# A change to a kernel

A Trainium2 kernel in Tile for eight cores. Each change is traced through the code before it is run; then its result is given, and at the end why.

## The inputs

From the reference program:

~~~python
kernel_name = 'mk_adaln_d1_jaxref_r8_dc4506'
_drawn_inputs = setup_float32
def setup_float32(seed: int=0):
    np.random.seed(seed)
    _w = jnp.asarray
    def _L0_attn_setup():
        import jax, jax.numpy as jnp
        import numpy as np
        HEADS = 16
        KV_HEADS = 4
        DIM_HEAD = 128
        DIM = 256
        ROPE_BASE = 10000.0
        def rotate_half(t):
            t1, t2 = jnp.split(t, 2, axis=-1)
            return jnp.concatenate((-t2, t1), axis=-1)
        def apply_rotary(t, cos, sin):
            return t * cos + rotate_half(t) * sin
        key = jax.random.key(0)
        ks = jax.random.split(key, 6)
        b, n = (4, 128)
        s = 1.0 / np.sqrt(DIM)
        x = jax.random.normal(ks[0], (b, n, DIM), dtype=jnp.float32)
        Wq = jax.random.normal(ks[1], (DIM, HEADS * DIM_HEAD), dtype=jnp.float32) * s
        Wk = jax.random.normal(ks[2], (DIM, KV_HEADS * DIM_HEAD), dtype=jnp.float32) * s
        Wv = jax.random.normal(ks[3], (DIM, KV_HEADS * DIM_HEAD), dtype=jnp.float32) * s
        Wo = jax.random.normal(ks[4], (HEADS * DIM_HEAD, DIM), dtype=jnp.float32) * s
        head_scale = 1.0 + 0.02 * jax.random.normal(ks[5], (1, HEADS, 1, 1), dtype=jnp.float32)
        return {'x': x, 'Wq': Wq, 'Wk': Wk, 'Wv': Wv, 'Wo': Wo, 'head_scale': head_scale}
    _L0_attn_in = _L0_attn_setup()
    def _L0_ffn_setup():
        import jax, jax.numpy as jnp
        import numpy as np
        TOP_K = 4
        key = jax.random.key(0)
        ks = jax.random.split(key, 5)
        H, I, E = (256, 96, 32)
        s = 0.02
        return {'hidden_states': jax.random.normal(ks[0], (1, 128, H), jnp.float32), 'router_w': jax.random.normal(ks[1], (E, H), jnp.float32) * s, 'gate_w': jax.random.normal(ks[2], (E, I, H), jnp.float32) * s, 'up_w': jax.random.normal(ks[3], (E, I, H), jnp.float32) * s, 'down_w': jax.random.normal(ks[4], (E, H, I), jnp.float32) * s}
    _L0_ffn_in = _L0_ffn_setup()
    _L0_c = _w((lambda *s: np.random.randn(*s).astype(np.float32) * 0.05)(4, 256))
    _L0_wmod = _w((lambda *s: np.random.randn(*s).astype(np.float32) * 0.05)(256, 6 * 256) * 256 ** (-0.5))
    _d = {'L0_attn_x': _L0_attn_in['x'], 'L0_attn_Wq': _L0_attn_in['Wq'], 'L0_attn_Wk': _L0_attn_in['Wk'], 'L0_attn_Wv': _L0_attn_in['Wv'], 'L0_attn_Wo': _L0_attn_in['Wo'], 'L0_attn_head_scale': _L0_attn_in['head_scale'], 'L0_ffn_router_w': _L0_ffn_in['router_w'], 'L0_ffn_gate_w': _L0_ffn_in['gate_w'], 'L0_ffn_up_w': _L0_ffn_in['up_w'], 'L0_ffn_down_w': _L0_ffn_in['down_w'], 'L0_c': _L0_c, 'L0_wmod': _L0_wmod}
    _x0 = _d['L0_attn_x']
    _d['L0_attn_x'] = jax.random.normal(jax.random.fold_in(jax.random.key(0), 1), (4, 1024, 256), dtype=_x0.dtype)
    del _x0
    return _d
def setup_float32(seed=0):
    import zlib
    import numpy as np
    out = dict(_drawn_inputs(seed))
    spreads = {}
    factors = {'L0_attn_head_scale': 8.0,
     'L0_ffn_router_w': 8.0,
     'L0_ffn_gate_w': 8.0,
     'L0_ffn_up_w': 8.0,
     'L0_ffn_down_w': 8.0}
    for name, (base, spread) in spreads.items():
        noise = np.random.default_rng([zlib.crc32(name.encode()), seed]).standard_normal(out[name].shape)
        drawn = base * np.exp(spread * noise) if base else spread * noise
        out[name] = jnp.asarray(drawn.astype(out[name].dtype))
    for name, factor in factors.items():
        out[name] = (out[name] * factor).astype(out[name].dtype)
    return out
def setup_inputs():
    return {k: jnp.asarray(v).astype(jnp.bfloat16) for k, v in setup_float32(0).items()}
~~~

## The kernel

This version passes the check below.

~~~python
import numpy as np
import ml_dtypes
import concourse.bass as bass
import concourse.tile as tile
from concourse import mybir
BF = mybir.dt.bfloat16
F32 = mybir.dt.float32
FH = mybir.dt.float16
ACTF = mybir.ActivationFunctionType
OP = mybir.AluOpType
GROUPS = [list(range(8))]
CORES = ("core_a", "core_b", "hbm")
def input_shard_spec():
    return {
        "L0_attn_x": (("core_a", "core_b"), None, None),
        "L0_c": (("core_a", "core_b"), None),
        "L0_ffn_gate_w": (CORES, None, None),
        "L0_ffn_up_w": (CORES, None, None),
        "L0_ffn_down_w": (CORES, None, None),
    }
def _consts():
    ident = np.eye(128, dtype=np.float32)
    k = np.arange(128)[:, None]
    q = np.arange(128)[None, :]
    tri = (k <= q).astype(np.float32)
    masks = np.stack([np.ones((128, 128), np.float32), tri, np.zeros((128, 128), np.float32)], axis=1)
    inv = 1.0 / 10000.0 ** (np.arange(0, 128, 2, dtype=np.float32) / 128.0)
    fr = np.arange(1024, dtype=np.float32)[None, :] * inv[:, None].astype(np.float32)
    cos = np.concatenate([np.cos(fr), np.cos(fr)], 0)
    sin = np.concatenate([np.sin(fr), -np.sin(fr)], 0)
    small = np.concatenate([ident, masks.reshape(128, 384)], 1)
    table = np.concatenate([ident, cos, sin], 1)
    return small.astype(ml_dtypes.bfloat16), table.astype(np.float16)
def kernel(tc, ins, outs):
    nc = tc.nc
    out = outs[0]
    x, c = ins["L0_attn_x"], ins["L0_c"]
    Wq, Wk, Wv, Wo = (ins["L0_attn_" + n] for n in ("Wq", "Wk", "Wv", "Wo"))
    hs, rw = ins["L0_attn_head_scale"], ins["L0_ffn_router_w"]
    gw, uw, dw, wmod = ins["L0_ffn_gate_w"], ins["L0_ffn_up_w"], ins["L0_ffn_down_w"], ins["L0_wmod"]
    V, S, P, T = nc.vector, nc.scalar, nc.gpsimd, nc.tensor
    small_np, table_np = _consts()
    small_d = nc.inline_tensor(small_np, name="small_consts")
    table_d = nc.inline_tensor(table_np, name="rope_table")
    half = V.partition_id() % 2
    from contextlib import ExitStack
    with ExitStack() as st:
        con = st.enter_context(tc.sbuf_pool(name="con", bufs=1))
        wk = st.enter_context(tc.sbuf_pool(name="wk", bufs=3))
        ps = st.enter_context(tc.psum_pool(name="ps", bufs=3))
        dr = st.enter_context(tc.tile_pool(name="dr", bufs=1, space=bass.MemoryType.DRAM))
        mhalf = con.tile([128, 8], F32, name="mhalf")
        P.memset(mhalf[:], -0.5)
        warm = con.tile([128, 1], F32, name="warm")
        P.memset(warm[:], 1.0)
        P.tensor_tensor(warm[:], warm[:], mhalf[:, 0:1], OP.pow)
        xs = con.tile([128, 8, 256], BF, name="xs")
        xv = x[0].rearrange("(t p) f -> p t f", p=128)
        nc.sync.dma_start(out=xs[:, 0:4], in_=xv[:, 0:4])
        cT = con.tile([128, 2], BF, name="cT")
        nc.scalar.dma_start(out=cT[:], in_=c[0].rearrange("(k p) -> p k", p=128), allow_slow_non_contiguous=True)
        nc.sync.dma_start(out=xs[:, 4:8], in_=xv[:, 4:8])
        setup = con.tile([128, 6144], BF, name="setup", tag="D")
        wm = setup[:, 0:3072].rearrange("p (k n) -> p k n", k=2)
        wmv = wmod[:, :].rearrange("(k p) n -> p k n", p=128)
        nc.scalar.dma_start(out=wm[:, :, 0:512], in_=wmv[:, :, 0:512])
        tab0 = con.tile([128, 2176], FH, name="tab0")
        ident = tab0[:, 0:128]
        tab = tab0[:, 128:2176].rearrange("p (a n) -> p a n", a=2)
        nc.sync.dma_start(out=tab0[:, 0:128], in_=table_d[:, 0:128])
        wks = con.tile([128, 2, 512], BF, name="wks")
        nc.sync.dma_start(out=wks[:], in_=Wk[:, :].rearrange("(k p) n -> p k n", p=128))
        wqs = con.tile([128, 2, 2048], BF, name="wqs", tag="A")
        wqv = Wq[:, :].rearrange("(k p) n -> p k n", p=128)
        nc.scalar.dma_start(out=wqs[:, :, 0:512], in_=wqv[:, :, 0:512])
        nc.sync.dma_start(out=tab0[:, 128:2176], in_=table_d[:, 128:2176])
        wvs = con.tile([128, 2, 512], BF, name="wvs")
        nc.scalar.dma_start(out=wvs[:], in_=Wv[:, :].rearrange("(k p) n -> p k n", p=128))
        sm = con.tile([128, 512], BF, name="sm")
        identb = sm[:, 0:128]
        nc.sync.dma_start(out=sm[:], in_=small_d[:, :])
        nc.sync.dma_start(out=wqs[:, :, 512:1024], in_=wqv[:, :, 512:1024])
        nc.sync.dma_start(out=wm[:, :, 512:1536], in_=wmv[:, :, 512:1536])
        gn = setup[:, 3072:3840].rearrange("p (t h) -> p t h", t=3)
        nc.sync.dma_start(out=gn, in_=gw[:, :, :].rearrange("e i h -> (e i) h").rearrange("(t p) h -> p t h", p=128))
        un = setup[:, 3840:4608].rearrange("p (t h) -> p t h", t=3)
        nc.sync.dma_start(out=un, in_=uw[:, :, :].rearrange("e i h -> (e i) h").rearrange("(t p) h -> p t h", p=128))
        dn = setup[:, 4608:5376].rearrange("p (k e i) -> p k e i", k=2, e=4)
        for k in range(2):
            nc.sync.dma_start(out=dn[:, k], in_=dw[:, k * 128:(k + 1) * 128, :].rearrange("e p i -> p e i"))
        nc.sync.dma_start(out=wqs[:, :, 1024:2048], in_=wqv[:, :, 1024:2048])
        wos = con.tile([128, 16, 256], BF, name="wos")
        nc.sync.dma_start(out=wos[:], in_=Wo[:, :].rearrange("(h p) n -> p h n", p=128))
        hsb = con.tile([128, 16], BF, name="hsb")
        nc.sync.dma_start(out=hsb[:], in_=hs[0].rearrange("h a b -> (a b) h").broadcast_to([128, 16]))
        rn = con.tile([32, 256], BF, name="rn")
        nc.sync.dma_start(out=rn[:], in_=rw[:, :])
        def ptile(shape, dt, tag):
            return ps.tile(shape, dt, tag=tag, name=tag, bufs={"s": 3, "po": 2, "m": 2, "y": 1}[tag])
        mv = con.tile([128, 8, 2], F32, name="mv")
        rstd = con.tile([128, 8], F32, name="rstd")
        ve = con.tile([128, 8], F32, name="ve")
        xn = con.tile([128, 8, 256], FH, name="xn", tag="E")
        def emit_ln(t0):
            for t in range(t0, t0 + 4):
                s6 = wk.tile([128, 6], F32, name="s6", bufs=4)
                V.bn_stats(s6[:], xs[:, t])
                V.bn_aggr(mv[:, t], s6[:])
            sl = slice(t0, t0 + 4)
            V.tensor_scalar(ve[:, sl], mv[:, sl, 1], 1e-5, None, OP.add)
            P.tensor_tensor(rstd[:, sl], ve[:, sl], mhalf[:, sl], OP.pow)
        def emit_xn(t0):
            for t in range(t0, t0 + 4):
                V.tensor_scalar(xn[:, t], xs[:, t], mv[:, t, 0:1], rstd[:, t:t + 1], OP.subtract, OP.mult)
        emit_ln(0)
        cf = con.tile([128, 2], F32, name="cf")
        S.activation(cf[:], cT[:], ACTF.Tanh, scale=0.5)
        sc0 = con.tile([128, 2], F32, name="sc0")
        V.scalar_tensor_tensor(sc0[:], cf[:], 1.0, cT[:], OP.add, OP.mult)
        scb = con.tile([128, 2], BF, name="scb")
        V.tensor_scalar(scb[:], sc0[:], 0.5, None, OP.mult)
        mods = con.tile([128, 4, 2], F32, name="mods")
        c1a = con.tile([128, 2, 2], F32, name="c1a")
        def emit_mod(a0):
            pm = ptile([128, 4], F32, "m")
            for a in range(2):
                off = (0, 256, 768, 1024)[a0 + a]
                for m in range(2):
                    for k in range(2):
                        T.matmul(pm[:, a * 2 + m:a * 2 + m + 1], wm[:, k, off + m * 128:off + (m + 1) * 128], scb[:, k:k + 1], start=(k == 0), stop=(k == 1))
            V.tensor_copy(mods[:, a0:a0 + 2].rearrange("p a b -> p (a b)"), pm[:])
            V.tensor_scalar(c1a[:, a0 // 2], mods[:, a0 + 1], 1.0, None, OP.add)
        gates = con.tile([128, 2, 256], F32, name="gates")
        def emit_gates():
            scB = con.tile([128, 2, 128], BF, name="scB")
            V.tensor_copy(scB[:], scb[:].unsqueeze(2).broadcast_to([128, 2, 128]))
            for a, off in enumerate((512, 1280)):
                pg = ptile([128, 256], F32, "m")
                for k in range(2):
                    T.matmul(pg[:], scB[:, k], wm[:, k, off:off + 256], start=(k == 0), stop=(k == 1))
                sg = wk.tile([128, 256], F32, name="sg", tag="f32t")
                V.tensor_scalar(sg[:], pg[:], 0.0, 2.0, OP.is_ge, OP.mult)
                mg = wk.tile([128, 256], F32, name="mg", tag="f32t")
                V.tensor_scalar(sg[:], sg[:], -1.0, None, OP.add)
                V.tensor_tensor(mg[:], pg[:], sg[:], OP.mult)
                V.scalar_tensor_tensor(gates[:, a], mg[:], 0.25, sg[:], OP.max, OP.mult)
        hT = con.tile([128, 2, 1024], FH, name="hT")
        def emit_hT(hf):
            for k in range(2):
                pt = ptile([128, 4, 128], FH, "m")
                for i in range(4):
                    T.transpose(pt[:, i], xn[:, hf * 4 + i, k * 128:(k + 1) * 128], ident)
                S.activation(hT[:, k, hf * 512:(hf + 1) * 512], pt[:].rearrange("p a b -> p (a b)"), ACTF.Identity, bias=mods[:, 0, k:k + 1], scale=c1a[:, 0, k:k + 1])
        emit_mod(0)
        emit_xn(0)
        emit_ln(4)
        emit_hT(0)
        emit_xn(4)
        emit_hT(1)
        hq = con.tile([128, 2, 512], FH, name="hq")
        for k in range(2):
            V.tensor_copy(hq[:, k].rearrange("p (j q) -> p j q", j=4), hT[:, k].rearrange("p (j h q) -> p j h q", j=4, h=2)[:, :, bass.ds(half, 1), :].rearrange("p j h q -> p j (h q)"))
        tabq = con.tile([128, 2, 512], FH, name="tabq")
        for k in range(2):
            V.tensor_copy(tabq[:, k].rearrange("p (j q) -> p j q", j=4), tab[:, k].rearrange("p (j h q) -> p j h q", j=4, h=2)[:, :, bass.ds(half, 1), :].rearrange("p j h q -> p j (h q)"))
        msk = con.tile([128, 2, 128], BF, name="msk")
        V.tensor_copy(msk[:], sm[:, 128:512].rearrange("p (a q) -> p a q", a=3)[:, bass.ds(1 - half, 2), :])
        xq = con.tile([128, 4, 256], BF, name="xq")
        V.tensor_copy(xq[:], xs[:].rearrange("p (j h) f -> p j h f", h=2)[:, :, bass.ds(half, 1), :].rearrange("p j h f -> p j (h f)"))
        V1 = con.tile([128, 8, 4, 129], BF, name="V1", tag="B")
        P.memset(V1[:, :, :, 128:129], 1.0)
        def emit_v(t):
            pv = ptile([128, 512], F32, "m")
            for k in range(2):
                T.matmul(pv[:], hT[:, k, t * 128:(t + 1) * 128], wvs[:, k], start=(k == 0), stop=(k == 1))
            S.copy(V1[:, t, :, 0:128], pv[:].rearrange("p (g d) -> p g d", g=4))
        def rope(dst, src_ps, cos, sin):
            qb = wk.tile([128, 512], FH, name="qb")
            S.copy(qb[:], src_ps[:])
            t1 = wk.tile([128, 512], FH, name="t1")
            t2 = wk.tile([128, 512], FH, name="t2")
            P.tensor_tensor(t1[:], qb[:], cos, OP.mult)
            V.tensor_tensor(t2[0:64], qb[64:128], sin[64:128], OP.mult)
            V.tensor_tensor(t2[64:128], qb[0:64], sin[0:64], OP.mult)
            V.tensor_tensor(dst, t1[:].rearrange("p (j q) -> p j q", j=4), t2[:].rearrange("p (j q) -> p j q", j=4), OP.add)
        kT = con.tile([128, 4, 1024], FH, name="kT")
        qTs = {}
        def emit_k(g, hf):
            pk = ptile([128, 512], F32, "m")
            for k in range(2):
                T.matmul(pk[:], wks[:, k, g * 128:(g + 1) * 128], hT[:, k, hf * 512:(hf + 1) * 512], start=(k == 0), stop=(k == 1))
            rope(kT[:, g, hf * 512:(hf + 1) * 512].rearrange("p (j q) -> p j q", j=4), pk, tab[:, 0, hf * 512:(hf + 1) * 512], tab[:, 1, hf * 512:(hf + 1) * 512])
        def emit_q(g, r, wq=None):
            h = g * 4 + r if wq is None else r
            src = wqs if wq is None else wq
            if r == 0:
                qTs[g] = con.tile([128, 4, 4, 128], FH, name="qT", bufs=2)
            pq = ptile([128, 512], F32, "m")
            for k in range(2):
                T.matmul(pq[:], src[:, k, h * 128:(h + 1) * 128], hq[:, k], start=(k == 0), stop=(k == 1))
            rope(qTs[g][:, :, r, :], pq, tabq[:, 0], tabq[:, 1])
        wloc = con.tile([128, 2304], BF, name="wloc", tag="F")
        WF = con.tile([128, 8, 2304], BF, name="WF")
        def emit_wprep():
            for a, src in enumerate((gn, un)):
                for k in range(2):
                    pt = ptile([128, 384], BF, "m")
                    for m in range(3):
                        T.transpose(pt[:, m * 128:(m + 1) * 128], src[:, m, k * 128:(k + 1) * 128], identb)
                    V.tensor_copy(wloc[:, a * 768 + k * 384:a * 768 + (k + 1) * 384], pt[:])
            for k in range(2):
                pt = ptile([128, 384], BF, "m")
                dv = dn[:, k].rearrange("p e i -> p (e i)")
                for m in range(3):
                    T.transpose(pt[:, m * 128:(m + 1) * 128], dv[:, m * 128:(m + 1) * 128], identb)
                V.tensor_copy(wloc[:, 1536:2304].rearrange("p (m n) -> p m n", m=3)[:, :, k * 128:(k + 1) * 128], pt[:].rearrange("p (m n) -> p m n", m=3))
            with tc.collective(replica_groups=GROUPS, shared_outs=[WF[:]], sems=1) as cc:
                (recv,) = cc.sems
                inc = cc.remote_dma_broadcast_einops(WF[:], wloc[:], remote_sem=recv, repeat="R p f -> S p R f")
                cc.wait_inc(recv, inc, acquire=[WF[:]])
        rT = con.tile([128, 2, 32], BF, name="rT")
        def emit_misc():
            pt = ptile([128, 2, 32], BF, "m")
            for k in range(2):
                T.transpose(pt[:, k], rn[:, k * 128:(k + 1) * 128], identb[0:32, 0:32])
            V.tensor_copy(rT[:], pt[:])
            P.tensor_tensor(wos[:], wos[:], hsb[:].unsqueeze(2).broadcast_to([128, 16, 256]), OP.mult)
        oT = con.tile([128, 4, 16, 128], FH, name="oT", tag="C")
        SCALE = float(1.0 / np.sqrt(128.0))
        rlb = con.tile([128, 64], F32, name="rlb")
        def emit_s(j, g):
            n = 2 * (j + 1)
            pT = wk.tile([128, 8, 512], BF, name="pT", bufs=2)
            for kt in range(n):
                s = ptile([128, 512], F32, "s")
                T.matmul(s[:], kT[:, g, kt * 128:(kt + 1) * 128], qTs[g][:, j].rearrange("p r q -> p (r q)"), start=True, stop=True)
                S.activation(pT[:, kt], s[:], ACTF.Exp, scale=SCALE)
            pm_ = pT[:, n - 2:n].rearrange("p a (r q) -> p a r q", r=4)
            (P if j >= 2 else V).tensor_tensor(pm_, pm_, msk[:].unsqueeze(2).broadcast_to([128, 2, 4, 128]), OP.mult)
            return pT
        def emit_pv(j, g, pT):
            n = 2 * (j + 1)
            on = wk.tile([128, 512], FH, name="on")
            for pr in range(2):
                po = ptile([128, 2, 129], F32, "po")
                for r in range(2):
                    rr = pr * 2 + r
                    for kt in range(n):
                        T.matmul(po[:, r], pT[:, kt, rr * 128:(rr + 1) * 128], V1[:, kt, g], start=(kt == 0), stop=(kt == n - 1))
                c0 = (j * 16) + g * 4 + pr * 2
                rl = rlb[:, c0:c0 + 2].unsqueeze(2)
                V.reciprocal(rl, po[:, :, 128:129])
                V.tensor_tensor(on[:, pr * 256:(pr + 1) * 256].rearrange("p (r d) -> p r d", r=2), po[:, :, 0:128], rl.broadcast_to([128, 2, 128]), OP.mult)
            pt = ptile([128, 4, 128], FH, "m")
            for r in range(4):
                T.transpose(pt[:, r], on[:, r * 128:(r + 1) * 128], ident)
            S.copy(oT[:, j, g * 4:(g + 1) * 4, :], pt[:])
        x1 = con.tile([128, 4, 256], F32, name="x1")
        h2T = con.tile([128, 2, 4, 128], FH, name="h2T")
        wT = con.tile([32, 2, 256], BF, name="wT")
        def emit_post(j):
            pw = ptile([128, 256], F32, "m")
            for h in range(16):
                T.matmul(pw[:], oT[:, j, h], wos[:, h], start=(h == 0), stop=(h == 15))
            ta = wk.tile([128, 256], F32, name="ta", tag="f32t")
            V.tensor_tensor(ta[:], pw[:], gates[:, 0], OP.mult)
            V.tensor_tensor(x1[:, j], ta[:], xq[:, j], OP.add)
            s6 = wk.tile([128, 6], F32, name="s6b")
            V.bn_stats(s6[:], x1[:, j])
            m2 = wk.tile([128, 2], F32, name="m2")
            V.bn_aggr(m2[:], s6[:])
            ve2 = wk.tile([128, 1], F32, name="ve2")
            V.tensor_scalar(ve2[:], m2[:, 1:2], 1e-5, None, OP.add)
            rs2 = wk.tile([128, 1], F32, name="rs2")
            P.tensor_tensor(rs2[:], ve2[:], mhalf[:, 0:1], OP.pow)
            xn2 = wk.tile([128, 256], FH, name="xn2")
            V.tensor_scalar(xn2[:], x1[:, j], m2[:, 0:1], rs2[:], OP.subtract, OP.mult)
            for k in range(2):
                pt = ptile([128, 128], FH, "m")
                T.transpose(pt[:], xn2[:, k * 128:(k + 1) * 128], ident)
                S.activation(h2T[:, k, j], pt[:], ACTF.Identity, bias=mods[:, 2, k:k + 1], scale=c1a[:, 1, k:k + 1])
            pr = ptile([128, 32], F32, "m")
            for k in range(2):
                T.matmul(pr[:], h2T[:, k, j], rT[:, k], start=(k == 0), stop=(k == 1))
            lg = wk.tile([128, 32], F32, name="lg")
            V.tensor_copy(lg[:], pr[:])
            t8 = wk.tile([128, 8], F32, name="t8")
            V.max(t8[:], lg[:])
            nm = wk.tile([128, 1], F32, name="nm")
            V.tensor_scalar(nm[:], t8[:, 0:1], -1.0, None, OP.mult)
            V.memset(t8[:, 4:8], -3.0e38)
            rep = wk.tile([128, 32], F32, name="rep")
            V.match_replace(rep[:], t8[:], lg[:], 3.0e38)
            ex = wk.tile([128, 32], F32, name="ex")
            S.activation(ex[:], lg[:], ACTF.Exp, bias=nm[:])
            V.tensor_tensor(rep[:], rep[:], lg[:], OP.not_equal)
            em = wk.tile([128, 32], F32, name="em")
            sm4 = wk.tile([128, 1], F32, name="sm4")
            V.scalar_tensor_tensor(em[:], ex[:], 0.5, rep[:], OP.mult, OP.mult, accum_out=sm4[:])
            rsm = wk.tile([128, 1], F32, name="rsm")
            V.reciprocal(rsm[:], sm4[:])
            wtok = wk.tile([128, 32], BF, name="wtok")
            V.tensor_scalar(wtok[:], em[:], rsm[:], 0.5, OP.mult, OP.mult)
            pt = ptile([32, 128], BF, "m")
            T.transpose(pt[:], wtok[:], identb)
            V.tensor_copy(wT[:, j // 2, (j % 2) * 128:(j % 2 + 1) * 128], pt[:])
        wBs = {}
        def emit_wb(pair, fresh=True):
            if fresh:
                wBs[pair] = con.tile([128, 24, 256], BF, name=f"wB{pair}", tag="DA"[pair])
            wB = wBs[pair]
            wd = dr.tile([32, 256], BF, name=f"wd{pair}")
            nc.sync.dma_start(out=wd[:], in_=wT[:, pair])
            wv = wB[:].rearrange("p (a m) n -> p a m n", m=3)
            sv = wd[:].rearrange("(a e) n -> e a n", e=4)
            pieces = [(0, 0, 96, 0), (0, 96, 32, 1), (1, 0, 64, 1), (1, 64, 64, 2), (2, 0, 32, 2), (2, 32, 96, 3)]
            for i, (m, p0, np_, e) in enumerate(pieces):
                src = sv[e:e + 1].broadcast_to([np_, 8, 256])
                nc.sync.dma_start(out=wv[p0:p0 + np_, :, m, :], in_=src)
        hfirst = con.tile([128, 2, 256], BF, name="hfirst")
        obs = [con.tile([128, 2, 256], BF, name=f"ob{p}") for p in range(2)]
        NI = 12
        def emit_gu(pair, i):
            G = ptile([128, 2, 256], F32, "s")
            U = ptile([128, 2, 256], F32, "po")
            for dst, base in ((G, 0), (U, 768)):
                for z in range(2):
                    r, m = divmod(2 * i + z, 3)
                    for k in range(2):
                        o = base + k * 384 + m * 128
                        T.matmul(dst[:, z], WF[:, r, o:o + 128], h2T[:, k, 2 * pair:2 * pair + 2].rearrange("p j q -> p (j q)"), start=(k == 0), stop=(k == 1))
            th = wk.tile([128, 2, 256], BF, name="th")
            S.activation(th[:], G[:], ACTF.Tanh, scale=0.5)
            av = wk.tile([128, 2, 256], BF, name="av")
            V.scalar_tensor_tensor(av[:], th[:], 1.0, G[:], OP.add, OP.mult)
            uv = wk.tile([128, 2, 256], BF, name="uv")
            V.tensor_tensor(uv[:], U[:], av[:], OP.mult)
            hv = hfirst if (pair, i) == (1, 0) else wk.tile([128, 2, 256], BF, name="hv")
            P.tensor_tensor(hv[:], uv[:], wBs[pair][:, 2 * i:2 * i + 2], OP.mult)
            return hv
        def emit_down(y, i, hv):
            for z in range(2):
                r, m = divmod(2 * i + z, 3)
                for tt in range(2):
                    T.matmul(y[:, tt], hv[:, z, tt * 128:(tt + 1) * 128], WF[:, r, 1536 + m * 256:1536 + (m + 1) * 256], start=(i == 0 and z == 0 and tt == 0), stop=(i == NI - 1 and z == 1), skip_group_check=True)
        def emit_ffn(pair, first=None):
            y = ptile([128, 2, 256], F32, "y")
            for i in range(NI):
                emit_down(y, i, first if first is not None and i == 0 else emit_gu(pair, i))
            ob = obs[pair]
            for tt in range(2):
                ty = wk.tile([128, 256], F32, name="ty", tag="f32t")
                V.tensor_tensor(ty[:], y[:, tt], gates[:, 1], OP.mult)
                V.tensor_tensor(ob[:, tt], ty[:], x1[:, 2 * pair + tt], OP.add)
        def emit_send(pair):
            ob = obs[pair]
            ev = con.tile([128, 8, 512], BF, name=f"ev{pair}", tag="BC"[pair])
            with tc.collective(replica_groups=GROUPS, shared_outs=[ev[:]], sems=1) as cc:
                (recv,) = cc.sems
                inc = cc.remote_dma_broadcast_einops(ev[:], ob[:].rearrange("p a b -> p (a b)"), remote_sem=recv, repeat="R p f -> S p R f")
                cc.wait_inc(recv, inc, acquire=[ev[:]])
            ov = out[:, :, :].rearrange("b (w j h p) f -> w b p h j f", w=2, j=2, h=2, p=128)
            evv = ev[:].rearrange("p (b h) (j f) -> b p h j f", h=2, j=2)
            for b in range(4):
                for h in range(2):
                    (nc.sync if h == 0 else nc.scalar).dma_start(out=ov[pair, b][:, h], in_=evv[b][:, h])
        def emit_check():
            ok = wk.tile([128, 64], F32, name="ok")
            cnt = wk.tile([128, 1], F32, name="cnt")
            V.tensor_scalar(ok[:], rlb[:], 1e20, None, OP.is_lt)
            V.scalar_tensor_tensor(ok[:], rlb[:], 1e-25, ok[:], OP.is_gt, OP.mult, accum_out=cnt[:])
            ones = wk.tile([128, 1], F32, name="ones")
            V.memset(ones[:], 1.0)
            pc = ptile([1, 1], F32, "m")
            T.matmul(pc[:], cnt[:], ones[:], start=True, stop=True)
            flag = con.tile([1, 1], mybir.dt.int32, name="flag")
            V.tensor_scalar(flag[:], pc[:], -1.0, 8192.0, OP.mult, OP.add)
            return nc.values_load(flag[0:1, 0:1], min_val=0, max_val=8192)
        def emit_exact():
            mq = wk.tile([128, 2, 128], F32, name="mq", bufs=1)
            for a in range(2):
                pt = ptile([128, 128], BF, "m")
                T.transpose(pt[:], msk[:, a], identb)
                V.tensor_scalar(mq[:, a], pt[:], -1.0, 1e30, OP.add, OP.mult)
            ss = con.tile([128, 1024], F32, name="ss", tag="E")
            scratch = con.tile([128, 2304], BF, name="scratch", tag="F")
            wqg = scratch[:, 0:1024].rearrange("p (k n) -> p k n", k=2)
            pq = scratch[:, 1024:2048]
            for g in range(4):
                nc.sync.dma_start(out=wqg, in_=wqv[:, :, g * 512:(g + 1) * 512])
                for r in range(4):
                    emit_q(g, r, wqg)
                for j in range(4):
                    n = 2 * (j + 1)
                    pT = wk.tile([128, 8, 512], BF, name="pT", bufs=2)
                    for r in range(4):
                        for c0 in range(0, n, 4):
                            w = min(4, n - c0) * 128
                            s_ = ptile([128, 512], F32, "s")
                            T.matmul(s_[:, 0:w], qTs[g][:, j, r], kT[:, g, c0 * 128:c0 * 128 + w], start=True, stop=True)
                            V.tensor_copy(ss[:, c0 * 128:c0 * 128 + w], s_[:, 0:w])
                        mt = ss[:, (n - 2) * 128:n * 128]
                        V.tensor_tensor(mt, mt, mq[:].rearrange("p a q -> p (a q)"), OP.add)
                        nm = wk.tile([128, 1], F32, name="nmx")
                        V.tensor_reduce(nm[:], ss[:, 0:n * 128], mybir.AxisListType.X, OP.max)
                        V.tensor_scalar(nm[:], nm[:], -SCALE, None, OP.mult)
                        S.activation(pq[:, 0:n * 128], ss[:, 0:n * 128], ACTF.Exp, bias=nm[:], scale=SCALE)
                        for c0 in range(0, n, 4):
                            w = min(4, n - c0)
                            pt = ptile([128, 4, 128], BF, "m")
                            for i in range(w):
                                T.transpose(pt[:, i], pq[:, (c0 + i) * 128:(c0 + i + 1) * 128], identb)
                            V.tensor_copy(pT[:, c0:c0 + w, r * 128:(r + 1) * 128], pt[:, 0:w])
                    emit_pv(j, g, pT)
            for j in range(4):
                emit_post(j)
            emit_wb(0, fresh=False)
            emit_ffn(0)
            emit_wb(1, fresh=False)
            emit_gu(1, 0)
        emit_k(0, 0)
        emit_q(0, 0)
        emit_k(0, 1)
        for r in range(1, 4):
            emit_q(0, r)
        for t in range(8):
            emit_v(t)
        prev = None
        for g in range(4):
            for j in range(4):
                pT = emit_s(j, g)
                if g == 0:
                    (emit_wprep, emit_gates, lambda: emit_mod(2), emit_misc)[j]()
                if g < 3:
                    if j < 2:
                        emit_k(g + 1, j)
                    emit_q(g + 1, j)
                if prev is not None:
                    emit_pv(*prev)
                    if prev[1] == 3:
                        emit_post(prev[0])
                prev = (j, g, pT)
        emit_pv(*prev)
        emit_post(3)
        emit_wb(0)
        emit_wb(1)
        bad = emit_check()
        emit_ffn(0)
        emit_gu(1, 0)
        with tc.If(bad != 0, preferred_fallthrough_block=False):
            emit_exact()
        emit_send(0)
        emit_ffn(1, hfirst)
        emit_send(1)
~~~

## The check

Each version is built for the chip and then run in the instruction-level simulator with its race detector on. The run must end, and the outputs must be finite and agree with the reference within bounds. A version can fail by a data race, a semaphore race, a deadlock, NaN or inf, wrong values, a read of memory that it has not written, or a refusal by the build. The simulator fills memory that was never written with NaN and refuses most reads of bytes that still belong to an earlier tile. Tile gives a tile its slot at its first write; tiles of one tag take their slots in the order in which the code first writes them, while other ready work may be reordered; a deadlock over slots is found when the kernel is built. The race detector takes semaphore waits and drains, with what follows from them, as order. Queue order serves between TensorE's matmuls and transposes, except in the row-tile case below; on another engine it does not order a compute instruction's write after an earlier compute instruction's read, whatever the distance. It also counts as data races, when nothing orders them, two engines on one PSUM bank and 32-partition quadrant, reads included; two matmuls from different row tiles of one tiling mode into one bank and quadrant; and two Pool instructions in which different Q7 cores both read or both write the same 16 partitions, the cores being counted from each operand's start partition. A wait on an engine's compute instruction covers its earlier compute instructions. Most reads of SBUF or PSUM bytes last written under another tensor's name are refused, padding included.

## Change 1, to the kernel above

~~~diff
--- before.py
+++ after.py
@@ -184,21 +184,18 @@
             V.tensor_tensor(t2[64:128], qb[0:64], sin[0:64], OP.mult)
             V.tensor_tensor(dst, t1[:].rearrange("p (j q) -> p j q", j=4), t2[:].rearrange("p (j q) -> p j q", j=4), OP.add)
         kT = con.tile([128, 4, 1024], FH, name="kT")
-        qTs = {}
+        qT = con.tile([128, 4, 4, 4, 128], FH, name="qT", tag="C")
         def emit_k(g, hf):
             pk = ptile([128, 512], F32, "m")
             for k in range(2):
                 T.matmul(pk[:], wks[:, k, g * 128:(g + 1) * 128], hT[:, k, hf * 512:(hf + 1) * 512], start=(k == 0), stop=(k == 1))
             rope(kT[:, g, hf * 512:(hf + 1) * 512].rearrange("p (j q) -> p j q", j=4), pk, tab[:, 0, hf * 512:(hf + 1) * 512], tab[:, 1, hf * 512:(hf + 1) * 512])
-        def emit_q(g, r, wq=None):
-            h = g * 4 + r if wq is None else r
-            src = wqs if wq is None else wq
-            if r == 0:
-                qTs[g] = con.tile([128, 4, 4, 128], FH, name="qT", bufs=2)
+        def emit_q(g, r):
+            h = g * 4 + r
             pq = ptile([128, 512], F32, "m")
             for k in range(2):
-                T.matmul(pq[:], src[:, k, h * 128:(h + 1) * 128], hq[:, k], start=(k == 0), stop=(k == 1))
-            rope(qTs[g][:, :, r, :], pq, tabq[:, 0], tabq[:, 1])
+                T.matmul(pq[:], wqs[:, k, h * 128:(h + 1) * 128], hq[:, k], start=(k == 0), stop=(k == 1))
+            rope(qT[:, g, :, r, :], pq, tabq[:, 0], tabq[:, 1])
         wloc = con.tile([128, 2304], BF, name="wloc", tag="F")
         WF = con.tile([128, 8, 2304], BF, name="WF")
         def emit_wprep():
@@ -225,21 +222,24 @@
                 T.transpose(pt[:, k], rn[:, k * 128:(k + 1) * 128], identb[0:32, 0:32])
             V.tensor_copy(rT[:], pt[:])
             P.tensor_tensor(wos[:], wos[:], hsb[:].unsqueeze(2).broadcast_to([128, 16, 256]), OP.mult)
-        oT = con.tile([128, 4, 16, 128], FH, name="oT", tag="C")
+        oTs = {}
         SCALE = float(1.0 / np.sqrt(128.0))
         rlb = con.tile([128, 64], F32, name="rlb")
         def emit_s(j, g):
             n = 2 * (j + 1)
             pT = wk.tile([128, 8, 512], BF, name="pT", bufs=2)
-            for kt in range(n):
+            for kt in [n - 2, n - 1] + list(range(n - 2)):
                 s = ptile([128, 512], F32, "s")
-                T.matmul(s[:], kT[:, g, kt * 128:(kt + 1) * 128], qTs[g][:, j].rearrange("p r q -> p (r q)"), start=True, stop=True)
+                T.matmul(s[:], kT[:, g, kt * 128:(kt + 1) * 128], qT[:, g, j].rearrange("p r q -> p (r q)"), start=True, stop=True)
                 S.activation(pT[:, kt], s[:], ACTF.Exp, scale=SCALE)
-            pm_ = pT[:, n - 2:n].rearrange("p a (r q) -> p a r q", r=4)
-            (P if j >= 2 else V).tensor_tensor(pm_, pm_, msk[:].unsqueeze(2).broadcast_to([128, 2, 4, 128]), OP.mult)
+                if kt == n - 1:
+                    pm_ = pT[:, n - 2:n].rearrange("p a (r q) -> p a r q", r=4)
+                    (P if j >= 2 else V).tensor_tensor(pm_, pm_, msk[:].unsqueeze(2).broadcast_to([128, 2, 4, 128]), OP.mult)
             return pT
         def emit_pv(j, g, pT):
             n = 2 * (j + 1)
+            if g == 0:
+                oTs[j] = con.tile([128, 16, 128], FH, name="oT", bufs=2)
             on = wk.tile([128, 512], FH, name="on")
             for pr in range(2):
                 po = ptile([128, 2, 129], F32, "po")
@@ -254,14 +254,14 @@
             pt = ptile([128, 4, 128], FH, "m")
             for r in range(4):
                 T.transpose(pt[:, r], on[:, r * 128:(r + 1) * 128], ident)
-            S.copy(oT[:, j, g * 4:(g + 1) * 4, :], pt[:])
+            S.copy(oTs[j][:, g * 4:(g + 1) * 4, :], pt[:])
         x1 = con.tile([128, 4, 256], F32, name="x1")
         h2T = con.tile([128, 2, 4, 128], FH, name="h2T")
         wT = con.tile([32, 2, 256], BF, name="wT")
         def emit_post(j):
             pw = ptile([128, 256], F32, "m")
             for h in range(16):
-                T.matmul(pw[:], oT[:, j, h], wos[:, h], start=(h == 0), stop=(h == 15))
+                T.matmul(pw[:], oTs[j][:, h], wos[:, h], start=(h == 0), stop=(h == 15))
             ta = wk.tile([128, 256], F32, name="ta", tag="f32t")
             V.tensor_tensor(ta[:], pw[:], gates[:, 0], OP.mult)
             V.tensor_tensor(x1[:, j], ta[:], xq[:, j], OP.add)
@@ -317,7 +317,8 @@
             for i, (m, p0, np_, e) in enumerate(pieces):
                 src = sv[e:e + 1].broadcast_to([np_, 8, 256])
                 nc.sync.dma_start(out=wv[p0:p0 + np_, :, m, :], in_=src)
-        hfirst = con.tile([128, 2, 256], BF, name="hfirst")
+        NPRE = 2
+        hpre = [con.tile([128, 2, 256], BF, name=f"hpre{i}") for i in range(NPRE)]
         obs = [con.tile([128, 2, 256], BF, name=f"ob{p}") for p in range(2)]
         NI = 12
         def emit_gu(pair, i):
@@ -335,7 +336,7 @@
             V.scalar_tensor_tensor(av[:], th[:], 1.0, G[:], OP.add, OP.mult)
             uv = wk.tile([128, 2, 256], BF, name="uv")
             V.tensor_tensor(uv[:], U[:], av[:], OP.mult)
-            hv = hfirst if (pair, i) == (1, 0) else wk.tile([128, 2, 256], BF, name="hv")
+            hv = hpre[i] if pair == 1 and i < NPRE else wk.tile([128, 2, 256], BF, name="hv")
             P.tensor_tensor(hv[:], uv[:], wBs[pair][:, 2 * i:2 * i + 2], OP.mult)
             return hv
         def emit_down(y, i, hv):
@@ -343,10 +344,15 @@
                 r, m = divmod(2 * i + z, 3)
                 for tt in range(2):
                     T.matmul(y[:, tt], hv[:, z, tt * 128:(tt + 1) * 128], WF[:, r, 1536 + m * 256:1536 + (m + 1) * 256], start=(i == 0 and z == 0 and tt == 0), stop=(i == NI - 1 and z == 1), skip_group_check=True)
-        def emit_ffn(pair, first=None):
+        def emit_ffn(pair, skip=0, lag=1, between=lambda i: None):
             y = ptile([128, 2, 256], F32, "y")
-            for i in range(NI):
-                emit_down(y, i, first if first is not None and i == 0 else emit_gu(pair, i))
+            hvs = list(hpre[:skip])
+            for i in range(NI + lag):
+                if skip <= i < NI:
+                    hvs.append(emit_gu(pair, i))
+                if i >= lag:
+                    emit_down(y, i - lag, hvs[i - lag])
+                between(i)
             ob = obs[pair]
             for tt in range(2):
                 ty = wk.tile([128, 256], F32, name="ty", tag="f32t")
@@ -383,13 +389,8 @@
                 T.transpose(pt[:], msk[:, a], identb)
                 V.tensor_scalar(mq[:, a], pt[:], -1.0, 1e30, OP.add, OP.mult)
             ss = con.tile([128, 1024], F32, name="ss", tag="E")
-            scratch = con.tile([128, 2304], BF, name="scratch", tag="F")
-            wqg = scratch[:, 0:1024].rearrange("p (k n) -> p k n", k=2)
-            pq = scratch[:, 1024:2048]
+            pq = con.tile([128, 1024], BF, name="pq", tag="F")
             for g in range(4):
-                nc.sync.dma_start(out=wqg, in_=wqv[:, :, g * 512:(g + 1) * 512])
-                for r in range(4):
-                    emit_q(g, r, wqg)
                 for j in range(4):
                     n = 2 * (j + 1)
                     pT = wk.tile([128, 8, 512], BF, name="pT", bufs=2)
@@ -397,7 +398,7 @@
                         for c0 in range(0, n, 4):
                             w = min(4, n - c0) * 128
                             s_ = ptile([128, 512], F32, "s")
-                            T.matmul(s_[:, 0:w], qTs[g][:, j, r], kT[:, g, c0 * 128:c0 * 128 + w], start=True, stop=True)
+                            T.matmul(s_[:, 0:w], qT[:, g, j, r], kT[:, g, c0 * 128:c0 * 128 + w], start=True, stop=True)
                             V.tensor_copy(ss[:, c0 * 128:c0 * 128 + w], s_[:, 0:w])
                         mt = ss[:, (n - 2) * 128:n * 128]
                         V.tensor_tensor(mt, mt, mq[:].rearrange("p a q -> p (a q)"), OP.add)
@@ -417,38 +418,53 @@
             emit_wb(0, fresh=False)
             emit_ffn(0)
             emit_wb(1, fresh=False)
-            emit_gu(1, 0)
+            for i in range(NPRE):
+                emit_gu(1, i)
         emit_k(0, 0)
         emit_q(0, 0)
         emit_k(0, 1)
         for r in range(1, 4):
             emit_q(0, r)
-        for t in range(8):
+        for t in range(4):
             emit_v(t)
-        prev = None
+        pend = []
+        def flush():
+            for a in pend:
+                emit_pv(*a)
+                if a[1] == 3:
+                    emit_post(a[0])
+            pend.clear()
+        def att(j, g):
+            pT = emit_s(j, g)
+            flush()
+            pend.append((j, g, pT))
+        extra = {0: emit_wprep, 1: emit_gates, 2: lambda: emit_mod(2), 3: emit_misc}
         for g in range(4):
-            for j in range(4):
-                pT = emit_s(j, g)
-                if g == 0:
-                    (emit_wprep, emit_gates, lambda: emit_mod(2), emit_misc)[j]()
-                if g < 3:
-                    if j < 2:
-                        emit_k(g + 1, j)
-                    emit_q(g + 1, j)
-                if prev is not None:
-                    emit_pv(*prev)
-                    if prev[1] == 3:
-                        emit_post(prev[0])
-                prev = (j, g, pT)
-        emit_pv(*prev)
-        emit_post(3)
+            if g:
+                emit_k(g, 0)
+                for r in range(4):
+                    emit_q(g, r)
+                emit_k(g, 1)
+            att(0, g)
+            extra[g]()
+            att(1, g)
+            if g == 0:
+                for t in range(4, 8):
+                    emit_v(t)
+        att(2, 0)
         emit_wb(0)
+        for g in range(1, 4):
+            att(2, g)
+        for g in range(4):
+            att(3, g)
+        flush()
+        bad = emit_check()
         emit_wb(1)
-        bad = emit_check()
         emit_ffn(0)
-        emit_gu(1, 0)
+        for i in range(NPRE):
+            emit_gu(1, i)
         with tc.If(bad != 0, preferred_fallthrough_block=False):
             emit_exact()
         emit_send(0)
-        emit_ffn(1, hfirst)
+        emit_ffn(1, NPRE)
         emit_send(1)
~~~

### Trace

Step 1, the diff in order.
- `qT` becomes one tile [128,4,4,4,128] fp16 under tag "C" in `con`; `emit_q` loses `wq`.
- `oT` (one tile, all four j) becomes `oTs[j]`, [128,16,128] fp16, made in `emit_pv` when `g == 0`, tag "oT", `bufs=2`.
- `emit_s` runs the two masked key tiles first and masks them inside the loop.
- `emit_post` and the copy in `emit_pv` read and write `oTs[j]`.
- `hfirst` becomes `hpre[0..1]`; `emit_ffn` gains `skip`, `lag`, `between`.
- `emit_exact` drops its Wq reload; `pq` takes tag "F"; it calls `emit_gu(1, i)` twice.
- The main order changes to att(0,g), att(1,g) over g, then j=2 over g, then j=3 over g; `emit_wb(0)` moves up.

Step 2, `qT` on tag "C". Besides `qT`, the tag is used only by `ev1` (`tag="BC"[pair]`), first written in `emit_send(1)` after the `If`. The last readers of `qT` are the score matmuls, those of `emit_exact` included, and all are emitted earlier. `emit_q(g, r)` writes `qT[:, g, :, r, :]`, shape [128,4,128], matching `rope`'s `p j q` view. Each g is written for r = 0..3 before att(0,g). Nothing is read unwritten.

Step 3, space. Is the total close to the limit? With 32-byte padding per tile, `con` comes to: xs 4096, D 12288, tab0 4352, wks 2048, A 12288, wvs 2048, sm 1024, wos 8192, rn 512, E 4096, gates 2048, scB 512, hT 4096, hq 2048, tabq 2048, msk 512, xq 2048, B 8256, kT 8192, C 16384, oT 2×4096, F 4608, WF 36864, rT 128, rlb 256, x1 4096, h2T 2048, wT 1024, hpre 2048, obs 2048, small tiles 448: 158848. `wk`: s6 128, f32t 3072, qb/t1/t2 9216, pT 16384, on 3072, eight small tags 768, xn2 1536, lg/rep/ex/em 1536, wtok 192, th/av/uv/hv 12288, ok 768, cnt and ones 192, mq 1024, nmx 96: 50272. The sum is 209120 against about 208 KiB, the usable figure in the Trainium skill's SBUF page. The change itself adds 1024. It fits.

Step 4, `emit_s`. For j=0, n=2: the list is [0, 1], and the mask runs at kt=1 on `pT[:, 0:2]`. For j=2, n=6: [4, 5, 0, 1, 2, 3], with the mask on `pT[:, 4:6]` after kt=5. For j=3: [6, 7, 0..5]. Every index is written once, and the mask follows both of its exps. Tile orders the mask after them and before the PV matmuls that read it. Values are unchanged.

Step 5, main order against producers. j ≤ 1 needs key tiles 0..3 and V1 tiles 0..3: `emit_v` for t = 0..3 comes first, and t = 4..7 come after att(1,0), before att(2,0), which needs 0..5. For post(0), the flush inside att(1,3) runs pv(0,3) and then post(0); gates (g=1), mod(2) (g=2) and misc (g=3, between att(0,3) and att(1,3)) have been emitted. att(2,0) flushes pv(1,3) and post(1), so `wT[:, 0]` is whole before `emit_wb(0)`. wB0 takes tag D from `setup`, whose last reader is `emit_mod(2)` at g=2. wB1 takes A after `emit_q(3,3)`. These hold.

Step 6, `oTs` in the main pass, two slots. pv(0,0) writes tile 0, slot a; pv(1,0) writes tile 1, slot b. pv(2,0) is emitted inside att(2,1), after post(0), the last reader of tile 0, so slot a is free. pv(3,0), inside att(3,1), follows post(1), so slot b is free. At most two are live here, and no cycle forms.

Step 7, `emit_ffn` with lag 1. At i=0 `emit_gu` runs alone; at i=1 gu(1) and then down(0); at i=12 only down(11). With skip=2 `hvs` begins as hpre[0], hpre[1]; i=2 appends gu(2) and runs down(1). `hv` has three slots and two are live. `start` holds only at i=0, z=0, tt=0; the second half then finds its bits cleared and overwrites, which the Trainium skill's PSUM page allows for disjoint columns. The down matmuls stay in order on TensorE. It closes.

Step 8, `emit_exact` and `oTs`. The loop there was not reordered: `for g in range(4):` outside, `for j in range(4):` inside, ending in `emit_pv(j, g, pT)`; the posts come afterwards, `for j in range(4): emit_post(j)`. `emit_pv` now makes a fresh tile whenever `g == 0`. How many are live at once?

g=0, j=0: new tile E0, first written by `S.copy(oTs[0][:, 0:4], ...)`; it takes slot a once post(2) of the main pass is done. g=0, j=1: E1 takes slot b after post(3). g=0, j=2: E2 needs slot a, so E0 must be released. E0 is still to be written by pv(0,1), pv(0,2), pv(0,3) at g = 1..3 and read by `emit_post(0)` after all four g. Its release depends on all those accessors. E3 likewise needs E1. Four tiles overlap in life and the tag has two slots.

Step 9, can reordering get E0's accessors ahead of E2's first write? Up to the blocked copy, pv(2,0) has transposed into a `pt` of PSUM tag "m" (`"m": 2`), which cannot be freed until the copy into E2 reads it. pv(3,0) holds the second "m" slot the same way for E3, or its score path still needs "m" slots for `pt = ptile([128, 4, 128], BF, "m")`. pv(0,1) must itself take an "m" tile after these, since tiles of one tag are first written in code order. So E0's g=1 copy waits on "m", "m" waits on the E2 copy, the E2 copy waits on slot a, and slot a waits on E0's g=1..3 copies and post(0). A cycle closes. Even with "m" unlimited, post(2) and later work could not break it without E0's posts running ahead, and those need "m" too.

Step 10, does the runtime condition spare it? `bad` should be zero on ordinary data, so the branch body need not execute. But the body is scheduled at build, inside `tc.If` as one unit, and slots are given there. The cycle lies wholly among instructions inside the block, so the branch not being taken does not remove it.

Step 11, remaining places. `pq` takes F after `wloc`, whose readers are long done; it is written over 0:n*128 by the activation before the transposes read that range. Exact's extra `emit_gu(1, 1)` rewrites hpre[1], ordered by Tile before `emit_ffn(1, NPRE)`. No new operand is placed illegally: Pool still reads only SBUF.

Step 12, weighing. Steps 2 to 7 and 11 close. Step 8 is certain on every schedule: four `oT` tiles live at once over two slots inside `emit_exact`, with the waits made circular through tag "m". It should be met when the kernel is scheduled, before any simulation. The forecast is a deadlock found by the build.

Verdict before the run: it deadlocks (chance of passing: 4 in 100).

### Result

The version deadlocked.

~~~text
concourse.bass_interp.DeadlockException: Deadlock detected!
Tile oT_2268 (needed by I-2305, InstTensorCopy from kernel.py::257) is waiting for a slot of tag 'oT' (without tag= or offset=, a tile's tag is its name) of pool 'con' (bufs=2); all of that tag's slots are held by oT_2074, oT_2153.
Tile m_2454 (needed by I-2455, InstMatmult from kernel.py::413) is waiting for a slot of tag 'm' (without tag= or offset=, a tile's tag is its name) of pool 'ps' (bufs=2); all of that tag's slots are held by m_2300, m_2439.
Tile s_2530 (needed by I-2531, InstMatmult from kernel.py::401) is waiting for a slot of tag 's' (without tag= or offset=, a tile's tag is its name) of pool 'ps' (bufs=3); all of that tag's slots are held by s_2470, s_2482, s_2516.
If the tiles on a line above must be live at the same time, raise bufs= for their tag or give some of them another tag.
Core 0, ins I-2444, InstTensorCopy from kernel.py::257 deadlocked waiting for instruction I-2305, InstTensorCopy from kernel.py::257 to start in instruction I-2444
Core 0, ins I-2456, InstMatmult from kernel.py::413 deadlocked waiting for instruction I-2455, InstMatmult from kernel.py::413 to start in instruction I-2456
Core 0, ins I-2457, InstTensorCopy from kernel.py::414 deadlocked waiting for instruction I-2456, InstMatmult from kernel.py::413 to complete in instruction I-2457
Core 0, ins I-2457, InstTensorCopy from kernel.py::414 deadlocked waiting for instruction I-2455, InstMatmult from kernel.py::413 to complete in instruction I-2457
Core 0, ins I-2465, InstActivation from kernel.py::408 deadlocked waiting for instruction I-2456, InstMatmult from kernel.py::413 to complete in instruction I-2465
Core 0, ins I-2465, InstActivation from kernel.py::408 deadlocked waiting for instruction I-2455, InstMatmult from kernel.py::413 to complete in instruction I-2465
[cut]
~~~

## Trying a fix

Step 8, with step 9's cycle, found this fault: `oT_2268` is the third tile of `emit_exact`, and `oT_2074` and `oT_2153` are its first two. `m_2300` and `m_2439` wait on blocked copies, so `m_2454`, needed by g=1, gets no slot.

~~~diff
--- before.py
+++ after.py
@@ -391,6 +391,6 @@
             ss = con.tile([128, 1024], F32, name="ss", tag="E")
             pq = con.tile([128, 1024], BF, name="pq", tag="F")
-            for g in range(4):
-                for j in range(4):
+            for j in range(4):
+                for g in range(4):
                     n = 2 * (j + 1)
                     pT = wk.tile([128, 8, 512], BF, name="pT", bufs=2)
@@ -414,5 +414,4 @@
                             V.tensor_copy(pT[:, c0:c0 + w, r * 128:(r + 1) * 128], pt[:, 0:w])
                     emit_pv(j, g, pT)
-            for j in range(4):
                 emit_post(j)
             emit_wb(0, fresh=False)
~~~

With j outside, each `oTs[j]` gets its four groups and its post before the next tile starts, so the two slots suffice and each wait points to earlier code. `qT` and `kT` keep all four groups, so the order is free. No space is added: the trace's 209120 bytes stand below about 208 KiB. `wT` is complete before `emit_wb(0, fresh=False)`. The remaining risk is a later fault that the build had not reached. Chance of passing: 88 in 100.

The patched version passed the check.

The run confirms that the build can place every tile and that the check passes; the patched version was not run on a chip. The patch cures the fault and keeps every line of the change. It gives up only the group-outer order of `emit_exact`. Raising `bufs=2` to four slots would instead add 8192 bytes, above the about 3,700 left by step 3's count. The pass need not have executed the branch's body.

## Why change 1 failed

A tile holds its slot until its last use, read or write, so the tiles of one tag whose lives must overlap, in whatever order the build may put the work, may not outnumber `bufs`. The message states the rule in its advice to raise `bufs=`. Before the change a single `oT` tile held all four j, so the group-outer loop in `emit_exact`, with its posts at the end, was safe.

On a chip. The build stops while the instructions are being ordered, so no program exists and nothing reaches a chip.

The trace in hindsight. The trace's forecast was right. Step 8 decided it: four `oT` tiles alive at once against `bufs=2`. Step 9 found the link through "m", which the message confirms; of its alternatives for j = 3 the first is likely the one met, since I-2444 waits for I-2305.

One claim in step 9 is false: `Even with "m" unlimited` the posts stay blocked because `those need "m" too`. Unlimited "m" slots would not block them; what that case does was not run.

Recounted and correct: the 209120 bytes of step 3, the 1024 added, the list orders of step 4 and the lag trips of step 7. The pass of the patched version bears out the main order of step 5 and the two slots of step 6.

To carry over. When one tile over all iterations is split into per-iteration tiles with fewer `bufs`, count the live tiles in every caller of the helper, including a branch rarely taken whose loop nest was not reordered.
